# A change to a kernel

A Trainium2 kernel in raw Bass for eight cores. Each change is traced through the code before it is run; then its result is given, and at the end why.

## The inputs

The reference program's inputs, by name, type and shape, before any split over the cores:

~~~text
L0_attn_a_x: float32 [8, 2048, 1024]
L0_attn_a_Wq: float32 [1024, 1024]
L0_attn_a_Wk: float32 [1024, 1024]
L0_attn_a_Wv: float32 [1024, 1024]
L0_attn_b_norm1_w: float32 [1024]
L0_attn_b_Wq: float32 [1024, 1024]
L0_attn_b_Wk: float32 [1024, 1024]
L0_attn_b_Wv: float32 [1024, 1024]
L0_attn_b_beta_w: float32 [1024, 1]
L0_attn_b_beta_b: float32 [1]
L0_attn_b_Wo: float32 [1024, 1024]
L0_attn_b_alpha_logit: float32 [1024]
L0_attn_b_norm2_w: float32 [1024]
L0_attn_b_w_gate: float32 [1024, 2048]
L0_attn_b_w_up: float32 [1024, 2048]
L0_attn_b_w_down: float32 [2048, 1024]
L0_ffn_w_router: float32 [1024]
L0_ffn_W1: float32 [1024, 4096]
L0_ffn_b1: float32 [4096]
L0_ffn_W2: float32 [4096, 1024]
L0_ffn_b2: float32 [1024]
~~~

## The kernel

This version passes the check below. Parts that the changes do not touch are left out, as marked.

~~~python
import numpy as np
import ml_dtypes
from contextlib import ExitStack
import concourse.bass as bass
import concourse.mybir as mybir
from concourse.bass_utils import run_bass_kernel_spmd
F32 = mybir.dt.float32
BF16 = mybir.dt.bfloat16
I32 = mybir.dt.int32
AF = mybir.ActivationFunctionType
ALU = mybir.AluOpType
AX = mybir.AxisListType.X
BF = ml_dtypes.bfloat16
P = 128
B = 8
T = 2048
D = 1024
HID = 2048
FF = 4096
GAMMA = 0.96875
C2 = 256
NT = T // P
# ... lines 23 to 33 stand in the diff
    c['ident16'] = np.eye(P, dtype=np.float32).astype(BF)
    c['ident32'] = np.eye(P, dtype=np.float32)
    c['ones32'] = np.ones((P, P), dtype=np.float32)
    jj = np.arange(P)[:, None]
    ii = np.arange(P)[None, :]
    c['mask_jle'] = (jj <= ii).astype(np.float32).astype(BF)
    c['mask_gt'] = (jj > ii).astype(np.float32).astype(BF)
    c['mask_jlt'] = (jj < ii).astype(np.float32).astype(BF)
    c['ones16'] = np.ones((P, 1), dtype=np.float32).astype(BF)
    tok = np.arange(P)[:, None] + P * np.arange(NT)[None, :]
    c['nlater'] = (T - 1 - tok).astype(np.float32)
    c['tokbig'] = (2 * T + tok).astype(np.float32)
    c['lane16'] = np.tile(np.arange(P, dtype=np.float32), (P, 1)).astype(BF)
    perm = np.zeros((P, 32), dtype=np.float32)
    perm[:, 0:8] = np.arange(8)
    perm[:, 8:15] = P * np.arange(1, 8)
    perm[:, 15:31] = P * np.arange(NT)
    perm[:, 31] = np.arange(P)
# ... lines 52 to 59 stand in the diff
    [('ab_m_lst', 3)],
# ... lines 61 to 68 stand in the diff
    [('a_wvdiag', 1), ('ab_asig', 1), ('ab_m_htr', 16)],
    [('a_wvmm', 1), ('ab_hem', 16), ('ab_m_hev', 16)],
    [('a_ld0', 128), ('ab_htr', 16), ('ab_m_rstd', 4)],
    [('a_ld1', 128), ('ab_hev', 16), ('ab_m_ms', 5)],
# ... lines 73 to 79 left out
    [('a_ownln', 16), ('ab_kev', 32)],
    [('a_owntr', 16), ('ab_dgmm', 4)],
    [('a_ownev', 16), ('ab_ssv', 1)],
    [('a_qmm', 16), ('ab_P0', 4)],
# ... lines 84 to 92 stand in the diff
    [('a_mmm', 16), ('ab_invCe', 24)],
    [('a_scan', 16), ('ab_MT', 1)],
    [('a_dots', 12)],
    [('a_prod', 14), ('ab_tmm0', 36)],
# ... lines 97 to 100 left out
    [('a_xlast', 32)],
# ... lines 102 to 187 left out
    [('ab_xst3', 16)],
    [('zrow', 16)],
    [('v0_ldw1', 64), ('v1_ldw1', 64)],
    [('v0_ldw2', 64), ('v1_ldw2', 64)],
# ... lines 192 to 198 stand in the diff
class Mem:
    def __init__(self, nc, es):
        self.nc = nc
        self.es = es
    def sb(self, name, shape, dtype):
        return self.es.enter_context(self.nc.sbuf_tensor(name, list(shape), dtype))
    def ps(self, name, shape, dtype=F32):
        return self.es.enter_context(self.nc.psum_tensor(name, list(shape), dtype))
# ... lines 207 to 213 stand in the diff
    cD = {}
    for nm, arr in consts.items():
        dt = BF16 if arr.dtype == BF else F32
        cD[nm] = nc.dram_tensor('c_' + nm, list(arr.shape), dt, kind='ExternalInput').ap()
    out = nc.dram_tensor('out', [T, D], F32, kind='ExternalOutput').ap()
    sel_dram = nc.dram_tensor('sel_dram', [T, SELW // 2], F32)
    y_dram = nc.dram_tensor('y_dram', [T, D], F32)
    upd_dram = nc.dram_tensor('upd_dram', [T // 2 + 1, D], F32)
    cD['zrow'] = nc.dram_tensor('c_zrow', [1, D], F32, kind='ExternalInput').ap()
# ... lines 223 to 231 stand in the diff
    for line in SIGNALS:
        h = b.es.enter_context(nc.semaphore(line[0][0]))
        base = 0
# ... lines 235 to 237 left out
    def sem(name):
        return handles[name]
    def at(name, count):
        return bases[name] + count
# ... lines 242 to 246 left out
    x_tok = b.sb('x_tok', (P, NT * D), F32)
    cS = {}
    for nm, arr in consts.items():
        dt = BF16 if arr.dtype == BF else F32
        cS[nm] = b.sb('cs_' + nm, arr.shape, dt)
# ... lines 252 to 260 left out
    w_sel = b.sb('w_sel', (P, 8), F32)
    fb1_s = b.sb('fb1_s', (P, FF // P), F32)
    mv = b.sb('a_mv', (P, 2 * B * NT), F32)
# ... lines 264 to 276 stand in the diff
    arena = (nc.sbuf_base + 31) // 32 * 32
    def at_kib(name, shape, dtype, kib):
        return nc.alloc_sbuf_tensor_at(name, list(shape), dtype, offset=arena + int(kib * 1024))
# ... lines 280 to 305 left out
    def stage_psum(name):
        es_ps = ExitStack()
        pa = [es_ps.enter_context(nc.psum_tensor(f'{name}_a{i}', [P, 512], F32)) for i in range(6)]
        pr = es_ps.enter_context(nc.psum_tensor(f'{name}_r', [P, 1024], F32))
        es_ps.close()
# ... lines 311 to 314 left out
    def center_router(v, r_bc):
        v.tensor_reduce(out=m_red[:, 0:1], in_=r_bc[:, :], axis=AX, op=ALU.add)
# ... lines 317 to 321 left out
    def router_dot_tile(v, inv, tt, i):
        ii = v.scalar_tensor_tensor(out=dot_scrs[inv][i % 2], in0=x_tok[:, tt * D:(tt + 1) * D], scalar=1.0, in1=r_bcs[inv][:, :],
                                    op0=ALU.mult, op1=ALU.mult, accum_out=m_dot[:, tt:tt + 1])
# ... lines 325 to 327 left out
    def emit_attn_a():
        wv32 = at_kib('wv32', (P, ND * D), F32, 0)
# ... lines 330 to 332 left out
        x_last = at_kib('x_last', (P, 2 * D), F32, 48)
        ring = at_kib('ring', (P, 2 * NSLOT * D), F32, 48)
        wvd = at_kib('wvd', (P, D), F32, 32)
        s_fm = at_kib('s_fm', (P, 2 * T), F32, 32)
        decay = at_kib('decay', (P, T), F32, 100)
        wvs_bc = at_kib('wvs_bc', (P, D), F32, 112)
        ownln = at_kib('ownln', (P, D), BF16, 116)
# ... lines 340 to 354 stand in the diff
        es_ps.close()
        y_fm3 = y_fm[:, :].rearrange('p (dt t) -> p dt t', dt=ND)
        def x_tile(n):
            slot = n % (2 * NSLOT)
# ... lines 359 to 396 stand in the diff
            g.reg_mov(bc2_reg, T - 1)
            g.reg_mov(bcz_reg, T // 2)
            for nm in consts:
                g.dma_start(out=cS[nm][:, :], in_=cD[nm]).then_inc(sem('ld_c'), 16)
# ... lines 401 to 419 stand in the diff
            g.dma_start(out=r_bcs[0][:, :], in_=wD['f_router'][0, :].partition_broadcast(P)).then_inc(sem('v0_ldr'), 16)
            g.dma_start(out=b2_bcs[0][:, :], in_=wD['fb2'][0, :].partition_broadcast(P)).then_inc(sem('v0_ldb2'), 16)
            g.dma_start(out=fb1_s[:, :], in_=wD['fb1']).then_inc(sem('ld_fb1'), 16)
            def state_product(c, side):
                tt = c + side * (NT // 2)
                sc = s_fm[:, (c % 2) * T:(c % 2 + 1) * T]
                g.tensor_tensor(out=x_tok[:, tt * D:(tt + 1) * D], in0=x_tok[:, tt * D:(tt + 1) * D],
                                in1=sc[:, side::2], op=ALU.mult).then_inc(sem('a_prod'), 1)
            def add_x(i):
                c, side = divmod(i, 2)
                tt = c + side * (NT // 2)
# ... lines 431 to 437 stand in the diff
                for side in range(2):
                    if c + side >= 2:
                        g.wait_ge(sem('a_dots'), at('a_dots', 2 * (c - 1) + side))
                    state_product(c, side)
                    add_x(2 * c + side)
            g.wait_ge(sem('a_mmm'), at('a_mmm', 2 * ND))
            fill_rows(g, 0)
            g.wait_ge(sem('a_xsum'), at('a_xsum', 2))
            g.dma_start(out=mod_buf[0]['w1'][:, :].rearrange('p (k n) -> p k n', k=ND),
# ... lines 447 to 508 stand in the diff
                c, side = divmod(i, 2)
                tt = c + side * (NT // 2)
                if i >= NT - 2:
# ... lines 512 to 516 left out
                s.activation(out=scr_s[:, 0:D], in_=x_tok[:, tt * D:(tt + 1) * D], func=AF.Identity, scale=1.0 / (32.0 * D),
                             accum_out=ag2[:, 2 * tt:2 * tt + 1])
                s.drain()
                s.activation(out=scr_s[:, D:2 * D], in_=x_tok[:, tt * D:(tt + 1) * D], func=AF.Square, scale=-1.0 / 32.0,
                             bias=ag2[:, 2 * tt:2 * tt + 1], accum_out=ag2[:, 2 * tt + 1:2 * tt + 2]).then_inc(sem('a_tstat'), 1)
        @blk.tensor
        def attn_a_tensor(t):
            t.wait_ge(sem('ld_c'), at('ld_c', total('ld_c')))
            t.wait_ge(sem('a_wvdiag'), at('a_wvdiag', 1))
            for dt in range(ND):
                ii = t.matmul(qps[:, dt * P:(dt + 1) * P], lhsT=cS['ones32'][:, :], rhs=wvd[:, dt * P:(dt + 1) * P],
# ... lines 528 to 552 stand in the diff
                if tt == 0:
                    t.wait_ge(sem('a_wq'), at('a_wq', 16))
                    t.wait_ge(sem('a_coef'), at('a_coef', 1))
                else:
                    t.wait_ge(sem('a_qev'), at('a_qev', tt))
                t.wait_ge(sem('a_ownev'), at('a_ownev', tt + 1))
                for h in range(2):
                    for dt in range(ND):
                        ii = t.matmul(qps[:, h * 512:(h + 1) * 512], lhsT=ownfm[:, dt * P:(dt + 1) * P],
                                      rhs=wq16[:, dt * D + h * 512:dt * D + (h + 1) * 512],
                                      start=(dt == 0), stop=(dt == ND - 1))
# ... lines 564 to 584 stand in the diff
                        ii = t.matmul(mps[c % 2][:, nq * 512:(nq + 1) * 512], lhsT=wk16[:, dt * D + c * P:dt * D + (c + 1) * P],
                                      rhs=y_fm[:, dt * T + nq * 512:dt * T + (nq + 1) * 512],
                                      start=(dt == 0), stop=(dt == ND - 1))
# ... lines 588 to 591 left out
            t.wait_ge(sem('a_yev'), at('a_yev', NT - 1))
            k_products(0, (0, 1)).then_inc(sem('a_mmm'), 1)
            k_products(0, (2,))
            t.wait_ge(sem('a_yev'), at('a_yev', NT))
            k_products(0, (3,)).then_inc(sem('a_mmm'), 1)
            t.wait_ge(sem('a_qev'), at('a_qev', NT))
            for c in range(1, ND):
                if c >= 2:
                    t.wait_ge(sem('a_scan'), at('a_scan', 2 * (c - 1)))
                k_products(c, (0, 1)).then_inc(sem('a_mmm'), 1)
# ... lines 602 to 672 stand in the diff
                ii = v.tensor_scalar(out=wvd[:, dt * P:(dt + 1) * P], in0=cS['ident32'][:, :], scalar1=wvs_col[:, dt:dt + 1],
                                     scalar2=None, op0=ALU.mult)
            ii.then_inc(sem('a_wvdiag'), 1)
            v.wait_ge(sem('a_wvmm'), at('a_wvmm', 1))
            v.tensor_reduce(out=wvs_mean, in_=qps[:, :], axis=AX, op=ALU.add)
# ... lines 678 to 694 stand in the diff
            v.memset(decay[:, 0:2], 0.0)
            v.memset(decay[:, 2:HT + 2], GAMMA)
            v.drain()
            def router_dot(i):
                c, side = divmod(i, 2)
                tt = c + side * (NT // 2)
# ... lines 701 to 719 left out
            v.wait_ge(sem('a_xlast'), at('a_xlast', 32))
            for side in range(2):
                tt = ND - 1 + side * (NT // 2)
                v.tensor_tensor(out=x_tok[:, tt * D:(tt + 1) * D], in0=x_tok[:, tt * D:(tt + 1) * D],
                                in1=s_fm[:, T + side:2 * T:2], op=ALU.mult)
                v.drain()
                v.tensor_tensor(out=x_tok[:, tt * D:(tt + 1) * D], in0=x_tok[:, tt * D:(tt + 1) * D],
                                in1=x_last[:, side * D:(side + 1) * D], op=ALU.add).then_inc(sem('a_xsum'), 1)
# ... lines 728 to 732 left out
    def xn_block(s, tb):
# ... lines 734 to 739 left out
        for tt in range(4 * tb, 4 * tb + 4):
            s.activation(out=rows[:, tt % 4 * SELW:tt % 4 * SELW + D], in_=x_tok[:, tt * D:(tt + 1) * D], func=AF.Identity,
                         scale=st['rstd'][:, tt:tt + 1], bias=st['nmr'][:, tt:tt + 1]).then_inc(sem('v1_xn'), 1)
# ... lines 743 to 778 left out
        for tt in range(lo, hi):
# ... lines 780 to 786 left out
    def norm_sqrt(s, g):
        lo, hi = NORM_GROUPS[g]
        s.wait_ge(sem('ab_rec'), at('ab_rec', g + 1))
        s.activation(out=ab_sq8[:, 2 * lo:2 * hi], in_=ab_rec8[:, 2 * lo:2 * hi], func=AF.Sqrt).then_inc(sem('ab_sq'), 1)
# ... lines 791 to 812 left out
    def h_evict(v, tt):
        v.wait_ge(sem('ab_htr'), at('ab_htr', tt + 1))
        sb, tl = divmod(tt, 4)
        v.tensor_tensor(out=h_fm[:, sb * 4096:(sb + 1) * 4096].rearrange('p (dt t) -> p dt t', dt=ND)[:, :, tl * P:(tl + 1) * P],
                        in0=htr[tt % 2][:, :].rearrange('p (dt t) -> p dt t', dt=ND),
                        in1=n1w.unsqueeze(2).to_broadcast([P, ND, P]), op=ALU.mult).then_inc(sem('ab_hev'), 1)
    def emit_mod(inv):
# ... lines 820 to 843 left out
        es_ps = ExitStack()
# ... lines 845 to 849 left out
        es_ps = ExitStack()
# ... lines 851 to 854 left out
        def mod_gpsimd(g):
# ... lines 856 to 862 left out
            g.dma_start(out=w2[:, :].rearrange('p (k n) -> p k n', k=ND),
                        in_=wD['fW2'].rearrange('(k p) n -> p k n', p=P)[:, 0:ND, :]).then_inc(sem(V + 'ldw2'), 16)
            for q in range(1, NQ4):
                g.wait_ge(sem(V + 'h1mm'), at(V + 'h1mm', up0[q]))
                g.dma_start(out=w1[:, :].rearrange('p (k n) -> p k n', k=ND),
                            in_=wD['fW1'].rearrange('(k p) n -> p k n', p=P)[:, :, q * D:(q + 1) * D]).then_inc(sem(V + 'ldw1'), 16)
                if inv == 0 and q == 3:
                    for h in range(2):
                        g.wait_ge(sem(V + 'h2mm'), at(V + 'h2mm', 40 + 8 * h))
                        g.dma_start(out=w2[:, :].rearrange('p (k n) -> p k n', k=ND)[:, :, h * 512:(h + 1) * 512],
                                    in_=wD['fW2'].rearrange('(k p) n -> p k n', p=P)[:, q * ND:(q + 1) * ND, h * 512:(h + 1) * 512]).then_inc(sem((V + 'ldw2', V + 'ldw2b')[h]), 16)
                else:
                    g.wait_ge(sem(V + 'h2mm'), at(V + 'h2mm', 16 * q))
                    g.dma_start(out=w2[:, :].rearrange('p (k n) -> p k n', k=ND),
                                in_=wD['fW2'].rearrange('(k p) n -> p k n', p=P)[:, q * ND:(q + 1) * ND, :]).then_inc(sem(V + 'ldw2'), 16)
                if inv == 0 and q == 1:
                    g.dma_start(out=bwk[:, :].rearrange('p (k n) -> p k n', k=ND), in_=wD['bWk'].rearrange('(k p) n -> p k n', p=P)).then_inc(sem('ab_wk_ld'), 16)
                    g.dma_start(out=n1w, in_=wD['b_n1']).then_inc(sem('ab_vecs'), 16)
                    g.dma_start(out=n2w, in_=wD['b_n2']).then_inc(sem('ab_vecs'), 16)
                    g.dma_start(out=alph, in_=wD['b_alpha']).then_inc(sem('ab_vecs'), 16)
                    g.dma_start(out=btw, in_=wD['b_betaw']).then_inc(sem('ab_vecs'), 16)
                    g.dma_start(out=swv_tmp[0:1, 0:1], in_=wD['b_betab']).then_inc(sem('ab_vecs'), 16)
                if inv == 0 and q == 2:
                    g.wait_ge(sem(V + 'h2ev'), at(V + 'h2ev', 16))
                    g.dma_start(out=bwv[:, :].rearrange('p (k n) -> p k n', k=ND), in_=wD['bWv'].rearrange('(k p) n -> p k n', p=P)).then_inc(sem('ab_wv_ld'), 16)
# ... lines 888 to 908 left out
        def mod_sync(s):
# ... lines 910 to 915 left out
            if inv == 0:
                for rt in range(8):
# ... lines 918 to 920 left out
                    s.dma_start(out=upd_dram.ap()[1 + rt * P:1 + (rt + 1) * P, :], in_=acc[:, rt * D:(rt + 1) * D]).then_inc(sem(V + f'upd{rt % 2}'), 16)
# ... lines 922 to 930 left out
        def mod_vector(v):
# ... lines 932 to 953 left out
            def rank_step(J):
# ... lines 955 to 957 left out
                c0 = J % 2 * T
# ... lines 959 to 965 left out
            def rank_late():
# ... lines 967 to 971 left out
                for J in range(NT - 4, NT):
                    jl = J - (NT - 4)
                    ii = v.scalar_tensor_tensor(out=cmp_[:, (4 * jl + jl) * P:(4 * jl + jl + 1) * P], in0=bc[:, J * P:(J + 1) * P],
                                                scalar=m_score[:, J:J + 1], in1=cS['mask_gt'][:, :], op0=ALU.is_ge, op1=ALU.mult,
                                                accum_out=m_a2[:, J:J + 1])
# ... lines 977 to 1081 left out
        def mod_scalar(s):
# ... lines 1083 to 1092 left out
            for tt in range(NT if inv == 0 else 0):
                s.activation(out=xn[:, tt * SELW:tt * SELW + D], in_=x_tok[:, tt * D:(tt + 1) * D], func=AF.Identity,
                             scale=st['rstd'][:, tt:tt + 1], bias=st['nmr'][:, tt:tt + 1]).then_inc(sem(V + 'xn'), 1)
            for tt in range(NT):
                s.activation(out=x_tok[:, tt * D:(tt + 1) * D], in_=x_tok[:, tt * D:(tt + 1) * D], func=AF.Identity,
                             scale=st['rstd1'][:, tt:tt + 1], bias=st['nmr'][:, tt:tt + 1]).then_inc(sem(V + 'xln'), 1)
            s.wait_ge(sem('ld_fb1'), at('ld_fb1', 16))
            for q, u, ft, r0, w in ((q, u, *unit) for q in range(NQ4) for u, unit in enumerate(ups[q])):
# ... lines 1101 to 1107 left out
                s.activation(out=h1q[:, ft * D + r0:ft * D + r0 + w], in_=h1ps[n % 4][:, 0:w], func=AF.Gelu_apprx_tanh,
                             bias=fb1_s[:, q * 8 + ft:q * 8 + ft + 1]).then_inc(sem(V + 'gelu'), 1)
                if q == 1 and u >= 8:
                    rt = u - 8
                    s.wait_ge(sem(V + 'h2ev'), at(V + 'h2ev', 2 * rt + 2))
                    s.activation(out=acc[:, rt * D:(rt + 1) * D], in_=acc[:, rt * D:(rt + 1) * D], func=AF.Identity,
                                 scale=w_sel[:, rt:rt + 1]).then_inc(sem(V + 'scl'), 1)
        @blk.tensor
        def mod_tensor(t):
# ... lines 1117 to 1150 left out
            for J in range(NT - 1, -1, -1) if inv == 0 else ():
                if J in (13, 11, 10):
                    score_rows(2 - (13, 11, 10).index(J))
                c0 = J % 2 * T
# ... lines 1155 to 1230 left out
    es_mtr.enter_context(nc.psum_tensor('ab_mpad', [P, T], F32))
# ... lines 1232 to 1235 left out
        for tt in range(lo, hi):
# ... lines 1237 to 1248 left out
    def m_normalize(s, tt):
        if tt >= 2:
            s.wait_ge(sem('ab_m_htr'), at('ab_m_htr', tt - 1))
        s.activation(out=m_rot[tt % 2][:, :], in_=x_tok[:, tt * D:(tt + 1) * D], func=AF.Identity,
                     scale=ab_rstd[:, tt:tt + 1]).then_inc(sem('ab_m_hem'), 1)
# ... lines 1254 to 1263 left out
        sb, tl = divmod(tt, 4)
# ... lines 1265 to 1267 left out
    def emit_attnb():
# ... lines 1269 to 1287 left out
        es_ps = ExitStack()
        bank = [es_ps.enter_context(nc.psum_tensor(f'ab_bank{i}', [P, 512], F32)) for i in range(8)]
        es_ps.close()
        es_ps = ExitStack()
# ... lines 1292 to 1300 left out
        def fm_sb(buf, sb, dt, lo=0, hi=512):
# ... lines 1302 to 1528 left out
        def attn_b_scalar(s):
            def h_tile(tt):
# ... lines 1531 to 1535 left out
                s.activation(out=m_rot[tt % 2][:, :], in_=x_tok[:, tt * D:(tt + 1) * D], func=AF.Identity,
                             scale=asc[:, tt:tt + 1], bias=bsc[:, tt:tt + 1]).then_inc(sem(V + 'hem'), 1)
# ... lines 1538 to 1569 left out
            for n in range(64):
                s.wait_ge(sem(V + 'pmm'), at(V + 'pmm', n + 1))
                if n < 32:
                    tt, h = divmod(n, 2)
                    ii = s.activation(out=u_tok[:, tt * D + h * 512:tt * D + (h + 1) * 512], in_=pj[n % 4][:, :], func=AF.Identity,
                                      scale=ab_kn[:, tt:tt + 1])
# ... lines 1576 to 1593 left out
            for i in range(NT):
# ... lines 1595 to 1607 left out
                s.activation(out=x_tok[:, i * D:(i + 1) * D], in_=x_tok[:, i * D:(i + 1) * D], func=AF.Identity, scale=ab_s1[:, i:i + 1],
                             bias=ab_nb[:, i:i + 1]).then_inc(sem(V + 'xl'), 1)
# ... lines 1610 to 1619 left out
        def attn_b_tensor(t):
# ... lines 1621 to 1740 left out
            def s_tile(h, c):
                side = side_of('s', h, c)
# ... lines 1743 to 1837 left out
    def emit_mlp():
# ... lines 1839 to 1842 left out
        def mlp_vector(v):
# ... lines 1844 to 1854 left out
            def block_scores(tb):
# ... lines 1856 to 1865 left out
                v.tensor_tensor(out=rank_bc[:, 12 * P:T].rearrange('p (q t) -> p q t', q=4),
                                in0=cS['ident32'][:, :].unsqueeze(1).to_broadcast([P, 4, P]),
                                in1=m_score[:, lo:hi].unsqueeze(2).to_broadcast([P, 4, P]), op=ALU.mult).then_inc(sem(V + 'm_sdiag'), 1)
            def rank_early(J):
                if J % 4 == 0:
                    v.wait_ge(sem(V + 'm_bcrow'), at(V + 'm_bcrow', J // 4 + 1))
                c0 = J * (J + 1) // 2 * P
# ... lines 1873 to 1875 left out
                v.scalar_tensor_tensor(out=cmp_early[:, c0 + J * P:c0 + (J + 1) * P], in0=rank_bc[:, J * P:(J + 1) * P], scalar=m_score[:, J:J + 1],
                                       in1=cS['mask_gt'][:, :], op0=ALU.is_ge, op1=ALU.mult, accum_out=m_a2[:, J:J + 1]).then_inc(sem('v1_cmp'), 1)
# ... lines 1878 to 1915 left out
        def mlp_scalar(s):
            m_group_root(s, 14, 15)
            m_normalize(s, 14)
            for fh in range(2):
                for tb in range(NTB):
                    gidx = fh * NTB + tb
                    for ft in range(ND):
# ... lines 1923 to 1930 left out
                        if fh == 1 and tb >= 1 and ft == 6:
                            s.wait_ge(sem(V + 'm_bc'), at(V + 'm_bc', tb))
                            s.activation(out=rank_bc[:, (tb - 1) * 512:tb * 512], in_=psA[3][:, 0:512], func=AF.Identity).then_inc(sem(V + 'm_bcrow'), 1)
# ... lines 1934 to 1936 left out
            for tt in range(NT - 4, NT - 1):
# ... lines 1938 to 1944 left out
                s.activation(out=mean, in_=mean, func=AF.Identity, scale=32.0).then_inc(sem(V + 'm_lst'), 1)
# ... lines 1946 to 1993 left out
        def mlp_gpsimd(g):
            def load_gate(fh):
                g.dma_start(out=wg_buf[:, :].rearrange('p (k n) -> p k n', k=ND), in_=wD['b_gate'].rearrange('(k p) n -> p k n', p=P)[:, :, fh * D:(fh + 1) * D]).then_inc(sem(V + f'wg{fh}'), 16)
            def load_up(fh):
                g.dma_start(out=wu_buf[:, :].rearrange('p (k n) -> p k n', k=ND), in_=wD['b_up'].rearrange('(k p) n -> p k n', p=P)[:, :, fh * D:(fh + 1) * D]).then_inc(sem(V + f'wu{fh}'), 16)
            def load_down(fh):
                g.dma_start(out=wd_buf[:, :].rearrange('p (k n) -> p k n', k=ND), in_=wD['b_down'].rearrange('(k p) n -> p k n', p=P)[:, fh * ND:(fh + 1) * ND, :]).then_inc(sem(V + f'wd{fh}'), 16)
# ... lines 2001 to 2006 left out
            g.dma_start(out=r_bcs[1][:, :], in_=wD['f_router'][0, :].partition_broadcast(P)).then_inc(sem('v1_ldr'), 16)
            load_down(0)
            g.wait_ge(sem(V + 'm_ms'), at(V + 'm_ms', 5))
            g.tensor_tensor(out=ab_rstd[:, NT - 1:NT], in0=ab_ms[:, NT - 1:NT], in1=half1[:, 0:1], op=ALU.pow).then_inc(sem(V + 'm_pow'), 1)
            g.dma_start(out=mod_buf[1]['w1'][:, :].rearrange('p (k n) -> p k n', k=ND),
                        in_=wD['fW1'].rearrange('(k p) n -> p k n', p=P)[:, :, 0:D]).then_inc(sem('v1_ldw1'), 16)
            fill_rows(g, 1)
            for tt in range(NT):
# ... lines 2015 to 2025 left out
                g.dma_start(out=x_tok[:, tt * D:(tt + 1) * D], in_=y_dram[tt * P:(tt + 1) * P, :],
                            accum_op=ALU.add).then_inc(sem(V + f'pk{tt % 4}'), 16)
            for tb in range(NTB - 1):
                g.wait_ge(sem(V + 'm_rec'), at(V + 'm_rec', tb + 1))
                g.tensor_tensor(out=st['rstd'][:, 4 * tb:4 * tb + 4], in0=m_rec[:, 4 * tb:4 * tb + 4], in1=half1[:, :],
                                op=ALU.pow).then_inc(sem(V + 'm_root'), 1)
            g.wait_ge(sem(V + 'm_dmm'), at(V + 'm_dmm', total(V + 'm_dmm')))
            g.dma_start(out=b2_bcs[1][:, :], in_=wD['fb2'][0, :].partition_broadcast(P)).then_inc(sem('v1_ldb2'), 16)
# ... lines 2034 to 2037 left out
def kernel(L0_attn_a_x, L0_attn_a_Wq, L0_attn_a_Wk, L0_attn_a_Wv, L0_attn_b_norm1_w, L0_attn_b_Wq, L0_attn_b_Wk, L0_attn_b_Wv, L0_attn_b_beta_w, L0_attn_b_beta_b, L0_attn_b_Wo, L0_attn_b_alpha_logit, L0_attn_b_norm2_w, L0_attn_b_w_gate, L0_attn_b_w_up, L0_attn_b_w_down, L0_ffn_w_router, L0_ffn_W1, L0_ffn_b1, L0_ffn_W2, L0_ffn_b2):
    x = np.ascontiguousarray(np.asarray(L0_attn_a_x, dtype=np.float32))
    consts = build_consts()
# ... lines 2041 to 2044 left out
    for nm, arr in consts.items():
        common['c_' + nm] = np.ascontiguousarray(arr)
    common['c_zrow'] = np.zeros((1, D), dtype=np.float32)
# ... lines 2048 to 2054 stand in the diff
~~~

## The check

Each version is built for the chip and then run in the instruction-level simulator with its race detector on. The run must end, and the outputs must be finite and agree with the reference within bounds. A version can fail by a data race, a semaphore race, a deadlock, NaN or inf, wrong values, a read of memory that it has not written, or a refusal by the build. The simulator fills memory that was never written with NaN and refuses most reads of bytes that still belong to an earlier tile. The race detector takes semaphore waits and drains, with what follows from them, as order. Queue order serves between TensorE's matmuls and transposes, except in the row-tile case below; on another engine it does not order a compute instruction's write after an earlier compute instruction's read, whatever the distance. It also counts as data races, when nothing orders them, two engines on one PSUM bank and 32-partition quadrant, reads included; two matmuls from different row tiles of one tiling mode into one bank and quadrant; and two Pool instructions in which different Q7 cores both read or both write the same 16 partitions, the cores being counted from each operand's start partition. A wait on an engine's compute instruction covers its earlier compute instructions. Most reads of SBUF or PSUM bytes last written under another tensor's name are refused, padding included.

## Change 1, to the kernel above

~~~diff
--- before.py
+++ after.py
@@ -23,11 +23,11 @@
 ND = D // P
 NDC = T // C2
 SELW = D + 32
-DVE_STATS = (0, 4)
+QB = 4
+QT = P // QB
 NGRP = 2 * NT
 NUNIT = 4 * NT
 NSLOT = 8
-NPE = 7
 HT = T // 2
 def build_consts():
     c = {}
@@ -52,8 +52,8 @@
     c['perm'] = perm
     c['eps_ln'] = np.full((P, 1), 1e-05, dtype=np.float32)
     c['eps_rms'] = np.full((P, 1), 1e-06, dtype=np.float32)
-    mean_scale = [-1.0 if bi in DVE_STATS else -32.0 for bi in range(B)]
-    c['mean_scale'] = np.tile(np.array(mean_scale, dtype=np.float32), (P, 1))
+    c['bn_scale'] = np.tile(np.array([-1.0, D], dtype=np.float32), (P, 2))
+    c['sum32'] = np.tile(np.eye(QT, dtype=np.float32), (QB, 1))
     return c
 SIGNALS = [
     [('a_wv0', 16), ('ab_xrl0', 64), ('ab_m_dmm', 64)],
@@ -61,8 +61,8 @@
     [('a_wv1', 16), ('ab_xrl1', 64), ('ab_m_xadd', 64)],
     [('a_wq', 16), ('ab_vecs', 80), ('ab_wg0', 16)],
     [('a_wk', 16), ('ab_wv_ld', 16), ('ab_wu0', 16)],
-    [('a_wvsum_v', 1), ('ab_xrl2', 64), ('ab_m_sil', 64)],
-    [('a_wvsum_s', 1), ('ab_xrl3', 64)],
+    [('ab_xrl2', 64), ('ab_m_sil', 64)],
+    [('ab_xrl3', 64)],
     [('a_wv2', 16)],
     [('a_wv3', 16)],
     [('ab_m_hem', 16)],
@@ -84,9 +84,8 @@
     [('a_qev', 16), ('ab_wos', 1)],
     [('a_stat', 32), ('ab_pmm', 64)],
     [('a_coef', 32), ('ab_pev', 64)],
-    [('a_diag', 112), ('ab_invT', 4)],
-    [('a_ymm', 64), ('ab_invTe', 4)],
-    [('a_z', 16)],
+    [('a_diag', 32), ('ab_invT', 4)],
+    [('a_ymm', 32), ('ab_invTe', 4)],
     [('a_ysum', 16), ('ab_invA', 24)],
     [('a_ytr', 16), ('ab_invAe', 24)],
     [('a_yev', 16), ('ab_invC', 24)],
@@ -192,7 +191,7 @@
     [('v0_ldw2b', 16)],
     [('v0_ldr', 16), ('v1_ldr', 16)],
     [('v0_ldb2', 16), ('v1_ldb2', 16)],
-    [('ld_c', 224)],
+    [('ld_c', 240)],
     [('ld_fb1', 16)],
     [('ab_m_pow', 1)],
 ]
@@ -207,7 +206,8 @@
 def build_nc():
     consts = build_consts()
     nc = bass.Bass('TRN2', target_bir_lowering=False)
-    x_all = nc.dram_tensor('x_all', [B, T, D], F32, kind='ExternalInput').ap()
+    x_all = nc.dram_tensor('x_all', [B * NT, P, D], F32, kind='ExternalInput').ap()
+    x_own = nc.dram_tensor('x_own', [T, D], F32, kind='ExternalInput').ap()
     wD = {}
     for nm, shape in [('aWq', [D, D]), ('aWk', [D, D]), ('aWv', [D, D]), ('f_router', [1, D]), ('fW1', [D, FF]), ('fb1', [P, FF // P]), ('fW2', [FF, D]), ('fb2', [1, D]), ('b_n1', [P, D // P]), ('bWq', [D, D]), ('bWk', [D, D]), ('bWv', [D, D]), ('b_betaw', [P, D // P]), ('b_betab', [1, 1]), ('bWo', [D, D]), ('b_alpha', [P, D // P]), ('b_n2', [P, D // P]), ('b_gate', [D, HID]), ('b_up', [D, HID]), ('b_down', [HID, D])]:
         wD[nm] = nc.dram_tensor(nm, shape, F32, kind='ExternalInput').ap()
@@ -223,9 +223,9 @@
     es = ExitStack()
     with es:
         b = Mem(nc, es)
-        emit(b, consts, cD, wD, x_all, out, sel_dram, upd_dram, y_dram)
+        emit(b, consts, cD, wD, x_all, x_own, out, sel_dram, upd_dram, y_dram)
     return nc
-def emit(b, consts, cD, wD, x_all, out, sel_dram, upd_dram, y_dram):
+def emit(b, consts, cD, wD, x_all, x_own, out, sel_dram, upd_dram, y_dram):
     nc = b.nc
     blk = b.es.enter_context(nc.Block())
     handles, bases, totals = ({}, {}, {})
@@ -264,13 +264,11 @@
     dotw = b.sb('a_dotw', (P, B * NT), F32)
     coef = b.sb('a_coef', (P, B * NT), F32)
     inv4 = b.sb('a_inv4', (P, 4), F32)
-    aw8 = b.sb('a_aw8', (P, 2 * B), F32)
-    nbias = b.sb('a_nbias', (P, NT), F32)
-    orst = b.sb('a_orst', (P, NT), F32)
+    orst = b.sb('a_orst', (P, QB * NT), F32)
+    half4 = b.sb('a_half4', (P, QB), F32)
     onmr = b.sb('a_onmr', (P, NT), F32)
-    nmean = b.sb('a_nmean', (P, NT), F32)
     inv8 = b.sb('a_inv8', (P, B * NT), F32)
-    sbn = b.sb('a_sbn', (P, 12), F32)
+    sbn = b.sb('a_sbn', (P, 24), F32)
     bn12 = mv[:, 0:12 * NT]
     ab_v8, ab_rec8, ab_sq8 = (dotw[:, k * 2 * NT:(k + 1) * 2 * NT] for k in range(3))
     m_rec, m_score, m_dot, m_a1, m_a2, m_red, m_nb, m_cum = (coef[:, k * NT:(k + 1) * NT] for k in range(8))
@@ -340,15 +338,15 @@
         ownfm = at_kib('ownfm', (P, D), BF16, 118)
         y16 = at_kib('y16', (P, D), BF16, 120)
         scr_v = at_kib('scr_v', (P, 2 * D), BF16, 122)
-        diag = at_kib('diag', (P, B * P), F32, 126)
-        scr_s = at_kib('scr_s', (P, 3 * D), BF16, 130)
+        wsum = at_kib('wsum', (P, B * QT), F32, 126)
+        scr_s = at_kib('scr_s', (P, 4 * D), BF16, 128)
         wvs_col = yag[:, 0:ND]
         wvs_mean = yag[:, ND:ND + 1]
         es_ps = ExitStack()
         yps = [es_ps.enter_context(nc.psum_tensor(f'yps{i}', [P, D], F32)) for i in range(2)]
         qps = es_ps.enter_context(nc.psum_tensor('qps', [P, D], F32))
-        trq = es_ps.enter_context(nc.psum_tensor('trq', [P, D], BF16))
-        try_ = es_ps.enter_context(nc.psum_tensor('try', [P, D], BF16))
+        turn = es_ps.enter_context(nc.psum_tensor('turn', [P, D], BF16))
+        mps_sum = es_ps.enter_context(nc.psum_tensor('mean_sum', [P, 512], F32))
         es_ps.close()
         es_ps = ExitStack()
         mps = [es_ps.enter_context(nc.psum_tensor(f'mps{i}', [P, T], F32)) for i in range(2)]
@@ -359,38 +357,38 @@
             return ring[:, slot * D:(slot + 1) * D]
         def unit_of(n):
             return n // 2
-        def z_of(tt):
-            return x_tok[:, (NT - 2 + tt % 2) * D:(NT - 1 + tt % 2) * D]
-        def diag_no(n):
-            return n // B * NPE + n % B + 1
-        def ymm_no(u):
-            return u // 4 * 4 + u % 4 + 1
-        def diag_of(n):
-            return diag[:, n % B * P:(n % B + 1) * P]
+        def tile_of(gi, j):
+            return 4 * gi + j
+        def wsum_of(gi, j):
+            return wsum[:, (gi % 2 * 4 + j) * QT:(gi % 2 * 4 + j + 1) * QT]
+        def bn_tiles(gi):
+            if gi % 2 == 0:
+                return ()
+            return (0, 1) if gi // 2 % 4 == 3 else (0,)
         @blk.sync
         def attn_a_sync(s):
             s.dma_start(out=upd_dram.ap()[0:1, :], in_=cD['zrow']).then_inc(sem('zrow'), 16)
+            def load_unit(u):
+                k = u % NSLOT
+                s.dma_start(out=ring[:, 2 * k * D:2 * (k + 1) * D].rearrange('p (q d) -> p q d', q=2),
+                            in_=x_all[2 * u:2 * u + 2, :, :].rearrange('q p d -> p q d')).then_inc(sem(f'a_ld{k}'), 16)
+            load_unit(0)
             for h in range(4):
                 s.dma_start(out=wv32[:, 2 * h * D:2 * (h + 1) * D].rearrange('p (k n) -> p k n', k=2),
                             in_=wD['aWv'].rearrange('(k p) n -> p k n', p=P)[:, 2 * h:2 * h + 2, :]).then_inc(sem(f'a_wv{h}'), 16)
-            s.wait_ge(sem('a_wv1'), at('a_wv1', 16))
-            for u in range(NUNIT):
+            for u in range(1, NUNIT):
                 if u >= NSLOT:
                     old = u - NSLOT
-                    s.wait_ge(sem('a_ymm'), at('a_ymm', ymm_no(old)))
-                    if old % 4 == 3:
-                        s.wait_ge(sem('a_z'), at('a_z', old // 4 + 1))
-                    if old % 4 == 0:
-                        s.wait_ge(sem('a_ownln'), at('a_ownln', old // 4 + 1))
-                tt, bi = u // 4, 2 * (u % 4)
-                k = u % NSLOT
-                s.dma_start(out=ring[:, 2 * k * D:2 * (k + 1) * D].rearrange('p (q d) -> p q d', q=2),
-                            in_=x_all[bi:bi + 2, tt * P:(tt + 1) * P, :].rearrange('b p d -> p b d')).then_inc(sem(f'a_ld{k}'), 16)
-            s.wait_ge(sem('a_ymm'), at('a_ymm', ymm_no(4 * (NT - 2) + 1)))
+                    tt, g = old // 4, old % 4 // 2
+                    s.wait_ge(sem('a_ymm'), at('a_ymm', 2 * tt + g + 1))
+                    if g == 0:
+                        s.wait_ge(sem('a_ownln'), at('a_ownln', tt + 1))
+                load_unit(u)
+            s.wait_ge(sem('a_ymm'), at('a_ymm', 2 * (NT - 2) + 1))
             s.wait_ge(sem('a_ownln'), at('a_ownln', NT - 1))
             for side in range(2):
                 tt = ND - 1 + side * (NT // 2)
-                s.dma_start(out=x_last[:, side * D:(side + 1) * D], in_=x_all[0, tt * P:(tt + 1) * P, :]).then_inc(sem('a_xlast'), 16)
+                s.dma_start(out=x_last[:, side * D:(side + 1) * D], in_=x_own[tt * P:(tt + 1) * P, :]).then_inc(sem('a_xlast'), 16)
         @blk.gpsimd
         def attn_a_gpsimd(g):
             g.reg_mov(bc_reg, T // 2 - 1)
@@ -401,19 +399,31 @@
             g.wait_ge(sem('a_wvmm'), at('a_wvmm', 1))
             g.dma_start(out=wq16[:, :].rearrange('p (k n) -> p k n', k=ND),
                         in_=wD['aWq'].rearrange('(k p) n -> p k n', p=P)).then_inc(sem('a_wq'), 16)
+            g.memset(half4[:, :], 0.5)
+            g.drain()
             for gi in range(NGRP):
+                tt = gi // 2
                 g.wait_ge(sem('a_coef'), at('a_coef', gi + 1))
-                for j in range(4):
-                    n = 4 * gi + j
-                    if n % B >= NPE:
-                        continue
-                    if gi >= 2 and j % 2 == 0:
-                        g.wait_ge(sem('a_ymm'), at('a_ymm', ymm_no(unit_of(n - B))))
-                    g.tensor_scalar(out=diag_of(n), in0=cS['ident32'][:, :], scalar1=coef[:, n:n + 1], scalar2=1.0,
-                                    op0=ALU.mult, op1=ALU.mult).then_inc(sem('a_diag'), 1)
+                if gi >= 2:
+                    g.wait_ge(sem('a_ymm'), at('a_ymm', gi - 1))
+                w0 = gi % 2 * 4 * QT
+                g.tensor_tensor(out=wsum[:, w0:w0 + 4 * QT].rearrange('p (j t) -> p j t', j=4),
+                                in0=cS['sum32'][:, :].unsqueeze(1).to_broadcast([P, 4, QT]),
+                                in1=coef[:, 4 * gi:4 * gi + 4].unsqueeze(2).to_broadcast([P, 4, QT]), op=ALU.mult).then_inc(sem('a_diag'), 1)
+                if gi % 2 == 0:
+                    g.tensor_tensor(out=orst[:, QB * tt:QB * (tt + 1)], in0=inv8[:, 4 * gi:4 * gi + 4], in1=half4[:, :], op=ALU.pow)
+                    g.drain()
+                    if tt >= 1:
+                        g.wait_ge(sem('a_owntr'), at('a_owntr', tt))
+                    for j in range(QB):
+                        lanes, n = slice(QT * j, QT * (j + 1)), tile_of(gi, j)
+                        ii = g.tensor_scalar(out=ownln[lanes, :], in0=x_tile(n)[lanes, :], scalar1=mv[lanes, 2 * n:2 * n + 1],
+                                             scalar2=orst[lanes, QB * tt + j:QB * tt + j + 1], op0=ALU.add, op1=ALU.mult)
+                        if j == QB - 1:
+                            ii.then_inc(sem('a_ownln'), 1)
+                        g.drain()
                 if gi == NGRP - 2:
-                    g.wait_ge(sem('a_ymm'), at('a_ymm', ymm_no(4 * (NT - 2) + 3)))
-                    g.wait_ge(sem('a_z'), at('a_z', NT - 1))
+                    g.wait_ge(sem('a_ymm'), at('a_ymm', 2 * (NT - 2) + 2))
                     g.dma_start(out=wk16[:, :].rearrange('p (k n) -> p k n', k=ND),
                                 in_=wD['aWk'].rearrange('(k p) n -> p k n', p=P)).then_inc(sem('a_wk'), 16)
             g.wait_ge(sem('a_ytr'), at('a_ytr', NT))
@@ -431,7 +441,7 @@
                 g.wait_ge(sem('a_prod'), at('a_prod', i + 1))
                 if i >= 4:
                     g.wait_ge(sem(f'a_xadd{i % 4}'), at(f'a_xadd{i % 4}', 16 * (i // 4)))
-                g.dma_start(out=x_tok[:, tt * D:(tt + 1) * D], in_=x_all[0, tt * P:(tt + 1) * P, :],
+                g.dma_start(out=x_tok[:, tt * D:(tt + 1) * D], in_=x_own[tt * P:(tt + 1) * P, :],
                             accum_op=ALU.add).then_inc(sem(f'a_xadd{i % 4}'), 16)
             for c in range(ND - 1):
                 g.wait_ge(sem('a_scan'), at('a_scan', 2 * c + 2))
@@ -447,62 +457,29 @@
                         in_=wD['fW1'].rearrange('(k p) n -> p k n', p=P)[:, :, 0:D]).then_inc(sem('v0_ldw1'), 16)
         @blk.scalar
         def attn_a_scalar(s):
-            def stats(gi):
-                js = [j for j in range(4) if 4 * (gi % 2) + j not in DVE_STATS]
+            def stats(gi, between=None):
+                js = [j for j in range(4) if j not in bn_tiles(gi)]
                 s.drain()
                 for q, j in enumerate(js):
-                    n = 4 * gi + j
+                    n = tile_of(gi, j)
                     u = unit_of(n)
                     s.wait_ge(sem(f'a_ld{u % NSLOT}'), at(f'a_ld{u % NSLOT}', 16 * (u // NSLOT + 1)))
-                    s.activation(out=scr_s[:, q * D:(q + 1) * D], in_=x_tile(n), func=AF.Identity, scale=1.0 / (32.0 * D),
+                    s.activation(out=scr_s[:, q * D:(q + 1) * D], in_=x_tile(n), func=AF.Identity, scale=-1.0 / D,
                                  accum_out=mv[:, 2 * n:2 * n + 1])
+                if between is not None:
+                    q_evict(between)
                 s.drain()
                 for q, j in enumerate(js):
-                    n = 4 * gi + j
-                    ii = s.activation(out=scr_s[:, q * D:(q + 1) * D], in_=x_tile(n), func=AF.Square, scale=-1.0 / 32.0,
+                    n = tile_of(gi, j)
+                    ii = s.activation(out=scr_s[:, q * D:(q + 1) * D], in_=x_tile(n), func=AF.Square,
                                       bias=mv[:, 2 * n:2 * n + 1], accum_out=mv[:, 2 * n + 1:2 * n + 2])
                 ii.then_inc(sem('a_stat'), 1)
-            def own_norm(tt):
-                s.wait_ge(sem('a_coef'), at('a_coef', 2 * tt + 1))
-                s.activation(out=orst[:, tt:tt + 1], in_=inv8[:, B * tt:B * tt + 1], func=AF.Sqrt)
-                s.drain()
-                s.activation(out=onmr[:, tt:tt + 1], in_=nmean[:, tt:tt + 1], func=AF.Identity, scale=orst[:, tt:tt + 1])
-                s.drain()
-                if tt >= 1:
-                    s.wait_ge(sem('a_owntr'), at('a_owntr', tt))
-                s.activation(out=ownln[:, :], in_=x_tile(B * tt), func=AF.Identity, scale=orst[:, tt:tt + 1],
-                             bias=onmr[:, tt:tt + 1]).then_inc(sem('a_ownln'), 1)
-            def z_scale(tt):
-                n = B * tt + NPE
-                s.wait_ge(sem('a_coef'), at('a_coef', 2 * tt + 2))
-                if tt >= 2:
-                    s.wait_ge(sem('a_ysum'), at('a_ysum', tt - 1))
-                s.activation(out=z_of(tt), in_=x_tile(n), func=AF.Identity, scale=coef[:, n:n + 1]).then_inc(sem('a_z'), 1)
             def q_evict(tt):
                 s.wait_ge(sem('a_qmm'), at('a_qmm', tt + 1))
-                if tt >= NT - 2:
-                    s.wait_ge(sem('a_ysum'), at('a_ysum', tt + 1))
-                for h in range(2):
-                    ii = s.activation(out=x_tok[:, tt * D + h * 512:tt * D + (h + 1) * 512],
-                                      in_=qps[:, h * 512:(h + 1) * 512], func=AF.Identity)
-                ii.then_inc(sem('a_qev'), 1)
-            for k, dt in enumerate((2, 3, 6, 7)):
-                if dt % 2 == 0:
-                    s.wait_ge(sem(f'a_wv{dt // 2}'), at(f'a_wv{dt // 2}', 16))
-                if k == 3:
-                    s.drain()
-                ii = s.activation(out=scr_s[:, k % 3 * D:(k % 3 + 1) * D], in_=wv32[:, dt * D:(dt + 1) * D], func=AF.Identity,
-                                  accum_out=wvs_col[:, dt:dt + 1])
-            ii.then_inc(sem('a_wvsum_s'), 1)
+                s.activation(out=x_tok[:, tt * D:(tt + 1) * D], in_=qps[:, :], func=AF.Identity, scale=32.0).then_inc(sem('a_qev'), 1)
             for tt in range(NT):
-                stats(2 * tt)
-                if tt >= 1:
-                    z_scale(tt - 1)
-                if tt >= 2:
-                    q_evict(tt - 2)
+                stats(2 * tt, tt - 2 if tt >= 2 else None)
                 stats(2 * tt + 1)
-                own_norm(tt)
-            z_scale(NT - 1)
             q_evict(NT - 2)
             q_evict(NT - 1)
             for i in (*range(NT - 3), NT - 2, NT - 3, NT - 1):
@@ -528,25 +505,25 @@
                               start=True, stop=True)
             ii.then_inc(sem('a_wvmm'), 1)
             def y_rows(gi):
-                tt = gi // 2
-                if gi % 2 == 0 and tt >= 2:
+                tt, g = gi // 2, gi % 2
+                if g == 0 and tt >= 2:
                     t.wait_ge(sem('a_ysum'), at('a_ysum', tt - 1))
+                t.wait_ge(sem('a_diag'), at('a_diag', gi + 1))
+                for h in range(2):
+                    for j in range(4):
+                        t.matmul(yps[tt % 2][QT * j:QT * (j + 1), h * 512:(h + 1) * 512], lhsT=wsum_of(gi, j),
+                                 rhs=x_tile(tile_of(gi, j))[:, h * 512:(h + 1) * 512], start=(g == 0), stop=(g == 1))
                 for j in range(4):
-                    n = 4 * gi + j
-                    if n % B >= NPE:
-                        continue
-                    t.wait_ge(sem('a_diag'), at('a_diag', diag_no(n)))
-                    for h in range(2):
-                        ii = t.matmul(yps[tt % 2][:, h * 512:(h + 1) * 512], lhsT=diag_of(n),
-                                      rhs=x_tile(n)[:, h * 512:(h + 1) * 512], start=(n % B == 0), stop=(n % B == NPE - 1))
-                    if j % 2 == 1 or n % B == NPE - 1:
-                        ii.then_inc(sem('a_ymm'), 1)
+                    n = tile_of(gi, j)
+                    ii = t.matmul(mps_sum[QT * j:QT * (j + 1), tt % 2:tt % 2 + 1], lhsT=wsum_of(gi, j),
+                                  rhs=mv[:, 2 * n:2 * n + 1], start=(g == 0), stop=(g == 1))
+                ii.then_inc(sem('a_ymm'), 1)
             def own_transpose(tt):
                 t.wait_ge(sem('a_ownln'), at('a_ownln', tt + 1))
                 if tt >= 1:
-                    t.wait_ge(sem('a_ownev'), at('a_ownev', tt))
+                    t.wait_ge(sem('a_yev'), at('a_yev', tt))
                 for dt in range(ND):
-                    ii = t.transpose(out=trq[:, dt * P:(dt + 1) * P], in_=ownln[:, dt * P:(dt + 1) * P],
+                    ii = t.transpose(out=turn[:, dt * P:(dt + 1) * P], in_=ownln[:, dt * P:(dt + 1) * P],
                                      identity=cS['ident16'][:, :])
                 ii.then_inc(sem('a_owntr'), 1)
             def own_project(tt):
@@ -564,21 +541,20 @@
                 ii.then_inc(sem('a_qmm'), 1)
             def y_transpose(tt):
                 t.wait_ge(sem('a_ysum'), at('a_ysum', tt + 1))
-                if tt >= 1:
-                    t.wait_ge(sem('a_yev'), at('a_yev', tt))
+                t.wait_ge(sem('a_ownev'), at('a_ownev', tt + 1))
                 for dt in range(ND):
-                    ii = t.transpose(out=try_[:, dt * P:(dt + 1) * P], in_=y16[:, dt * P:(dt + 1) * P],
+                    ii = t.transpose(out=turn[:, dt * P:(dt + 1) * P], in_=y16[:, dt * P:(dt + 1) * P],
                                      identity=cS['ident16'][:, :])
                 ii.then_inc(sem('a_ytr'), 1)
             y_rows(0)
             for tt in range(1, NT):
+                own_transpose(tt - 1)
                 y_rows(2 * tt - 1)
-                own_transpose(tt - 1)
-                y_rows(2 * tt)
                 own_project(tt - 1)
                 y_transpose(tt - 1)
+                y_rows(2 * tt)
+            own_transpose(NT - 1)
             y_rows(2 * NT - 1)
-            own_transpose(NT - 1)
             def k_products(c, nqs):
                 for nq in nqs:
                     for dt in range(ND):
@@ -602,71 +578,59 @@
                 k_products(c, (2, 3)).then_inc(sem('a_mmm'), 1)
         @blk.vector
         def attn_a_vector(v):
-            for dt in (0, 1, 4, 5):
+            for dt in range(ND):
                 if dt % 2 == 0:
                     v.wait_ge(sem(f'a_wv{dt // 2}'), at(f'a_wv{dt // 2}', 16))
-                ii = v.tensor_reduce(out=wvs_col[:, dt:dt + 1], in_=wv32[:, dt * D:(dt + 1) * D], axis=AX, op=ALU.add)
-            ii.then_inc(sem('a_wvsum_v'), 1)
-            def tiles(gi):
-                for j in range(4):
-                    if j == 2 and gi % 2 == 1 and gi >= 3:
-                        own_evict(gi // 2 - 1)
-                        y_finish(gi // 2 - 1)
-                    n = 4 * gi + j
+                v.tensor_reduce(out=wvs_col[:, dt:dt + 1], in_=wv32[:, dt * D:(dt + 1) * D], axis=AX, op=ALU.add)
+            def dots(gi, js):
+                for j in js:
+                    n = tile_of(gi, j)
                     u = unit_of(n)
                     v.wait_ge(sem(f'a_ld{u % NSLOT}'), at(f'a_ld{u % NSLOT}', 16 * (u // NSLOT + 1)))
                     v.scalar_tensor_tensor(out=scr_v[:, j % 2 * D:(j % 2 + 1) * D], in0=x_tile(n), scalar=1.0, in1=wvs_bc[:, :],
                                            op0=ALU.mult, op1=ALU.mult, accum_out=dotw[:, n:n + 1])
-                    if 4 * (gi % 2) + j in DVE_STATS:
-                        v.bn_stats(sbn[:, 0:6], x_tile(n)[:, 0:512])
-                        v.bn_stats(sbn[:, 6:12], x_tile(n)[:, 512:1024])
-                    elif j == 1:
-                        v.drain()
-                        v.bn_aggr(mv[:, 8 * gi:8 * gi + 2], sbn[:, :])
+                    if j in bn_tiles(gi):
+                        v.bn_stats(sbn[:, 12 * j:12 * j + 6], x_tile(n)[:, 0:512])
+                        v.bn_stats(sbn[:, 12 * j + 6:12 * j + 12], x_tile(n)[:, 512:1024])
+                v.drain()
+            def bn_finish(gi):
+                js = bn_tiles(gi)
+                for j in js:
+                    n = tile_of(gi, j)
+                    v.bn_aggr(mv[:, 2 * n:2 * n + 2], sbn[:, 12 * j:12 * j + 12])
+                v.drain()
+                n0 = tile_of(gi, js[0])
+                v.tensor_tensor(out=mv[:, 2 * n0:2 * n0 + 2 * len(js)], in0=mv[:, 2 * n0:2 * n0 + 2 * len(js)],
+                                in1=cS['bn_scale'][:, 0:2 * len(js)], op=ALU.mult)
                 v.drain()
             def coefs(gi):
                 c0 = 4 * gi
                 v.wait_ge(sem('a_stat'), at('a_stat', gi + 1))
-                v.tensor_scalar(out=inv4[:, 0:4], in0=mv[:, 2 * c0 + 1:2 * c0 + 8:2], scalar1=1e-05, scalar2=None, op0=ALU.add)
-                if gi % 2 == 0:
-                    tt = gi // 2
-                    v.tensor_scalar(out=nmean[:, tt:tt + 1], in0=mv[:, 2 * c0:2 * c0 + 1], scalar1=-1.0, scalar2=None, op0=ALU.mult)
+                v.tensor_scalar(out=inv4[:, 0:4], in0=mv[:, 2 * c0 + 1:2 * c0 + 8:2], scalar1=D * 1e-05, scalar2=None, op0=ALU.add)
                 v.drain()
                 v.reciprocal(out=inv8[:, c0:c0 + 4], in_=inv4[:, 0:4])
                 v.drain()
                 v.tensor_tensor(out=coef[:, c0:c0 + 4], in0=dotw[:, c0:c0 + 4], in1=inv8[:, c0:c0 + 4],
                                 op=ALU.mult).then_inc(sem('a_coef'), 1)
-                v.drain()
-            def mean_term(tt):
-                c0 = B * tt
-                v.tensor_tensor(out=aw8[:, 0:B], in0=coef[:, c0:c0 + B], in1=cS['mean_scale'][:, :], op=ALU.mult)
-                v.drain()
-                v.scalar_tensor_tensor(out=aw8[:, B:2 * B], in0=mv[:, 2 * c0:2 * c0 + 16:2], scalar=1.0, in1=aw8[:, 0:B],
-                                       op0=ALU.mult, op1=ALU.mult, accum_out=nbias[:, tt:tt + 1])
             def own_evict(tt):
                 v.wait_ge(sem('a_owntr'), at('a_owntr', tt + 1))
                 if tt >= 1:
                     v.wait_ge(sem('a_qmm'), at('a_qmm', tt))
-                v.tensor_copy(ownfm[:, :], trq[:, :]).then_inc(sem('a_ownev'), 1)
+                v.tensor_copy(ownfm[:, :], turn[:, :]).then_inc(sem('a_ownev'), 1)
             def y_finish(tt):
-                v.wait_ge(sem('a_ymm'), at('a_ymm', ymm_no(4 * tt + 3)))
-                v.wait_ge(sem('a_z'), at('a_z', tt + 1))
+                v.wait_ge(sem('a_ymm'), at('a_ymm', 2 * tt + 2))
                 if tt >= 1:
                     v.wait_ge(sem('a_ytr'), at('a_ytr', tt))
-                v.drain()
-                for h in range(2):
-                    ii = v.scalar_tensor_tensor(out=y16[:, h * 512:(h + 1) * 512], in0=yps[tt % 2][:, h * 512:(h + 1) * 512],
-                                                scalar=nbias[:, tt:tt + 1], in1=z_of(tt)[:, h * 512:(h + 1) * 512], op0=ALU.add, op1=ALU.add)
-                ii.then_inc(sem('a_ysum'), 1)
+                v.tensor_scalar(out=y16[:, :], in0=yps[tt % 2][:, :], scalar1=mps_sum[:, tt % 2:tt % 2 + 1], scalar2=None,
+                                op0=ALU.add).then_inc(sem('a_ysum'), 1)
             def y_evict(tt):
                 v.wait_ge(sem('a_ytr'), at('a_ytr', tt + 1))
-                try3 = try_[:, :].rearrange('p (dt t) -> p dt t', dt=ND)
+                try3 = turn[:, :].rearrange('p (dt t) -> p dt t', dt=ND)
                 if tt == 0:
                     v.tensor_copy(y_fm3[:, :, 0:1], try3[:, :, 1:2])
                     v.tensor_copy(y_fm3[:, :, 1:P], try3[:, :, 1:P]).then_inc(sem('a_yev'), 1)
                 else:
                     v.tensor_copy(y_fm3[:, :, tt * P:(tt + 1) * P], try3).then_inc(sem('a_yev'), 1)
-            v.wait_ge(sem('a_wvsum_s'), at('a_wvsum_s', 1))
             v.wait_ge(sem('ld_c'), at('ld_c', total('ld_c')))
             v.drain()
             for dt in range(ND):
@@ -678,17 +642,23 @@
             v.drain()
             v.tensor_scalar(out=wvs_mean, in0=wvs_mean, scalar1=-1.0 / D, scalar2=None, op0=ALU.mult)
             v.drain()
-            v.tensor_scalar(out=wvs_bc[:, :], in0=qps[:, :], scalar1=wvs_mean, scalar2=None, op0=ALU.add)
+            v.tensor_scalar(out=wvs_bc[:, :], in0=qps[:, :], scalar1=wvs_mean, scalar2=float(D), op0=ALU.add, op1=ALU.mult)
             v.drain()
             for tt in range(NT):
-                tiles(2 * tt)
+                dots(2 * tt, (0, 1))
+                if tt >= 1:
+                    coefs(2 * tt - 1)
+                    own_evict(tt - 1)
+                dots(2 * tt, (2, 3))
+                if tt >= 1:
+                    y_finish(tt - 1)
+                dots(2 * tt + 1, (0, 1))
+                bn_finish(2 * tt + 1)
                 coefs(2 * tt)
-                if tt >= 2:
-                    y_evict(tt - 2)
-                tiles(2 * tt + 1)
-                coefs(2 * tt + 1)
-                mean_term(tt)
-            y_evict(NT - 2)
+                if tt >= 1:
+                    y_evict(tt - 1)
+                dots(2 * tt + 1, (2, 3))
+            coefs(2 * NT - 1)
             own_evict(NT - 1)
             y_finish(NT - 1)
             y_evict(NT - 1)
@@ -2048,7 +2018,12 @@
     in_maps = []
     for c in range(B):
         m = dict(common)
-        m['x_all'] = np.ascontiguousarray(np.concatenate([x[c:c + 1], x[:c], x[c + 1:]]))
+        own = x[c].reshape(NT, QB, QT, D)
+        rest = np.concatenate([x[:c], x[c + 1:]]).reshape(B - 1, NT, QB, QT, D)
+        first = np.stack([np.stack([own[:, j] if q == j else rest[q - (q > j), :, j] for q in range(QB)], axis=1) for j in range(QB)], axis=1)
+        second = rest[QB - 1:].transpose(1, 2, 0, 3, 4)
+        m['x_all'] = np.ascontiguousarray(np.stack([first, second], axis=1)).reshape(B * NT, P, D)
+        m['x_own'] = x[c]
         in_maps.append(m)
     res = run_bass_kernel_spmd(nc, in_maps, core_ids=list(range(B)))
     return np.stack([np.asarray(res.results[c]['out']) for c in range(B)], axis=0)
~~~

### Trace

1. Hunks in order.
 - Constants: `DVE_STATS` and `NPE` go, `QB=4` and `QT=32` come. `mean_scale` becomes `bn_scale` [128,4] and `sum32` [128,32].
 - `SIGNALS`: `a_wvsum_v`, `a_wvsum_s` and `a_z` go; `a_diag` and `a_ymm` become 32; `ld_c` becomes 240.
 - DRAM: `x_all` is [128,128,1024]; `x_own` is new.
 - SBUF: `aw8`, `nbias`, `nmean` go; `orst` and `sbn` grow; `half4` is new; `wsum` replaces `diag`; `scr_s` is 4*D.
 - PSUM: one `turn` replaces `trq` and `try_`; `mps_sum` is new.
 - Sync: ring loads. Pool: `wsum`, `orst`, `ownln`. ACT: statistics and `q_evict`. PE: 32-column products, shared `turn`. DVE: new order. Host: new packing.

2. Host packing. `first` stacks q inside and j outside, giving (NT,j,q,QT,D). `second` is (4,NT,j,QT,D) transposed to (NT,j,q,QT,D). Stacking on axis 1 gives tile index 8*tt+4*g+j, equal to `tile_of(2*tt+g, j)`. For j=2 the q blocks are rest0, rest1, own, rest2; group 1 holds rest3 to rest6. Each token quarter therefore meets all eight batches once, and own data sits on lanes 32j to 32j+31, exactly the `lanes` slice of Pool.

3. Arithmetic. ACT gives mv[2n] = -mean and mv[2n+1] = D*var. `bn_finish` multiplies (mean, var) by (-1, D), the same pair. `inv4` = D*(var+1e-5). `wvs_bc` carries an extra D, so `coef` = dot/(var+eps), as before. `sum32[p,t]` is 1 where p%32==t, so output row 32j+t sums four batches per group. `mps_sum` gathers coef*(-mean), the old `nbias`. `orst` = sqrt(inv8) = rstd/32, and `q_evict` multiplies by 32. The values agree.

4. Counts. The old constants number 14 (224/16); one goes and two come, so 15*16 = 240. One `a_diag` and one `a_ymm` per group gives 32 each. The last increment for `a_ownln` comes at j=3, giving 16. `a_ld{k}` receives 8 loads of 16, which is 128. No printed wait on a removed name remains.

5. Space. PSUM: `yps` 4 banks, `qps` 2, `turn` 2048 bytes = 1, `mps_sum` 1; eight in total. `wsum` is 8*32*4 = 1 KiB at 126 and `scr_s` is 8 KiB at 128 to 136, the old end. Other SBUF growth is under 300 bytes.

6. Do the 32-row products break the written bits? `yps[tt % 2][QT*j:QT*(j+1), ...]` starts at 0, 32, 64 or 96. The Trainium skill's PSUM page says that `first_mm` clears the bank only on the quadrants written, and that groups in different quadrants are independent. For j=1, h=0 the start touches bank 0 of that `yps`, quadrant 1 only. In `mps_sum`, start at g=0 also clears the bit of the other column, but the groups run 0,1,2,3 in order, so the other column is already complete. All contract over K=128, so no second row tile appears. The column position equals the output start partition, a legal form.

7. Can DVE read bank 7 or `yps` while PE writes it? `y_finish(tt)` waits `a_ymm` 2tt+2. PE then does `own_project(tt)` into `qps` and `y_transpose(tt)`, which waits `a_ysum` tt+1, before `y_rows(2*tt+2)`. For tt=0: `y_rows(1)`, wait `a_ysum` 1, then `y_rows(2)` writes column 1 of bank 7. `t.wait_ge(sem('a_ysum'), at('a_ysum', tt + 1))` closes it. The scalar pointer of `y_finish` lies in PSUM beside a PSUM `in0`; the skill's PSUM page limits tensor inputs to one and excludes pointer scalars.

8. `turn` is shared. `own_transpose(tt)` waits `a_yev` tt (eviction of y tt-1), `y_transpose(tt)` waits `a_ownev` tt+1. The bank alternates write, read, write, read. `qps`: `own_project(tt)` waits `a_qev` tt. At the end `mps[1]` covers banks 4 to 7; PE waits `a_yev` NT and `a_qev` NT before c=1. `own_project(15)` and `y_transpose(15)` are not in printed lines; they must lie in 588 to 591, and their definitions carry the waits.

9. Does the order deadlock? Trip tt=2. DVE: dots(4), `coefs(3)`, `own_evict(1)`, `y_finish(1)`, dots(5), `coefs(4)`, `y_evict(1)`. `own_evict(1)` needs `own_transpose(1)`: `a_ownln` 2 (Pool after coef 3, issued in trip 1) and `a_yev` 1 (trip 1). `y_finish(1)` needs `y_rows(3)`: `a_diag` 4, from coef 4, just issued. `y_evict(1)` needs `own_project(1)`, which needs `q_evict(0)`; ACT runs that inside `stats(4)`, which needs loads freed by `y_rows(0)`. First trip: `y_rows(0)` needs coefs(0) only. Last: `coefs(31)` follows all dots, then `own_evict(15)`. Pool at gi=30 waits `a_ymm` 30 from group 29, whose weights are already issued. No cycle.

10. Ring reuse. Unit 8 has old=0 and waits `a_ymm` 1 and `a_ownln` 1; unit 10 waits `a_ymm` 2. ACT, DVE and PE reads all precede `a_ymm` through `a_stat`, `a_coef` and `a_diag`; Pool's read precedes `a_ownln`. `x_last` covers 48 to 56 KiB, tile slots 0 and 1, last used by group 28; waits are `a_ymm` 29 and `a_ownln` 15. The offset of `wk16` is left out. Its new wait still covers everything up to group 29, as did the old one.

11. Pool cores: does `ownln[32:64]`, counted from its start partition, clash with whole-width instructions? It is served by different cores than a 128-partition operation would use there. `orst` is followed by `g.drain()`, and every j iteration ends in `g.drain()`, so adjacent slices and the next `wsum` are ordered. `half4` is drained before use. `sum32` is read after `a_coef`, which DVE signals only after waiting `ld_c`. Both scalar pointers are fp32 in SBUF. No PSUM operand appears on Pool.

12. `wsum` parity: Pool at gi waits `a_ymm` gi-1, so group gi-2 has been consumed. `ownln` waits `a_owntr` tt. `y16` waits `a_ytr` tt, `ownfm` waits `a_qmm` tt.

13. Same-engine hazards. ACT drains before each pass; `scr_s` slots 0 to 3 serve up to four tiles. The `q_evict` placed between passes touches `qps` and `x_tok` only, and the drain after it still precedes the bias reads. On DVE, each `dots` call ends in a drain, so `scr_v` halves, `sbn` and `dotw` are ordered; `bn_finish` drains after each stage; `inv4` is drained before its next write. ACT and DVE write disjoint `mv` columns. `wvs_col` is now reduced on DVE alone, followed by a drain before `wvd`.

14. Weighing. No step left an open fault. The riskiest new access is the shared bank `mps_sum`, read by DVE and rewritten by PE for the next tile; `y_transpose`'s wait on `a_ysum` closes it. Pool's partition slices are next, closed by the drain in each j iteration. What remains is builder acceptance of these operands and the left-out lines. The forecast is a pass.

Verdict before the run: it passes the check (chance of passing: 83 in 100).

### Result

The version passed the check. It also gave the right result on a Trainium2 chip.

## Why change 1 passed

A near version failed with a semaphore race:

~~~text
SemaphoreRace: DVE (I-2387) waits for semaphore $235 ld_c >= 224, which can be met by Pool (I-266) (incremented it to 16), Pool (I-267) (incremented it to 32), Pool (I-268) (incremented it to 48), Pool (I-269) (incremented it to 64), Pool (I-270) (incremented it to 80), Pool (I-271) (incremented it to 96), Pool (I-272) (incremented it to 112), Pool (I-273) (incremented it to 128), Pool (I-274) (incremented it to 144), Pool (I-275) (incremented it to 160), Pool (I-276) (incremented it to 176), Pool (I-277) (incremented it to 192), Pool (I-278) (incremented it to 208), Pool (I-279) (incremented it to 224) and also by Pool (I-267) (incremented it to 32), Pool (I-268) (incremented it to 48), Poo [cut]
~~~

From that version to this one:

~~~diff
--- before.py
+++ after.py
@@ -192,5 +192,5 @@
     [('v0_ldr', 16), ('v1_ldr', 16)],
     [('v0_ldb2', 16), ('v1_ldb2', 16)],
-    [('ld_c', 224)],
+    [('ld_c', 240)],
     [('ld_fb1', 16)],
     [('ab_m_pow', 1)],
@@ -420,5 +420,7 @@
                         ii = g.tensor_scalar(out=ownln[lanes, :], in0=x_tile(n)[lanes, :], scalar1=mv[lanes, 2 * n:2 * n + 1],
                                              scalar2=orst[lanes, QB * tt + j:QB * tt + j + 1], op0=ALU.add, op1=ALU.mult)
-                    ii.then_inc(sem('a_ownln'), 1)
+                        if j == QB - 1:
+                            ii.then_inc(sem('a_ownln'), 1)
+                        g.drain()
                 if gi == NGRP - 2:
                     g.wait_ge(sem('a_ymm'), at('a_ymm', 2 * (NT - 2) + 2))
~~~

The easiest place to break is the load of the constants. The change drops `mean_scale` and adds `bn_scale` and `sum32`, so the dictionary goes from 14 entries to 15. The loop `for nm in consts:` gives one Pool DMA each, every one with `.then_inc(sem('ld_c'), 16)`: 15 × 16 = 240. Both printed waits, on TensorE and VectorE, use `total('ld_c')`, so the declared number must grow too. `[('ld_c', 240)]` does that.

The near version kept `[('ld_c', 224)]`. Its message says that VectorE's wait for 224 can be met by I-266 to I-279, which is 14 increments, and also by a set that begins with I-267. With 15 loads in flight, any 14 reach 224, so one constant can be missing when the wait opens. At 240 all 15 are needed and only one set meets it.

The rule comes from the message, and the Trainium skill's page on DMA agrees: DMAs that share a semaphore can fill each other's count, and nothing orders them across the engines.

The second hunk adds `g.drain()` after each Pool slice of `ownln`. It orders the slices against whole-width Pool instructions that use different Q7 cores on the same partitions, a separate hazard that the message does not report. Of the rest, the shared bank `mps_sum` is a risk. `t.wait_ge(sem('a_ysum'), at('a_ysum', tt + 1))` in `y_transpose` holds back the next tile's products until VectorE has read it.

The trace in hindsight. The forecast was right. Step 4 decided the point that the near version got wrong: "one goes and two come, so 15*16 = 240", recounted and correct. Step 11 names the drain in each j iteration, which the near version also lacked. Step 6 closes its PSUM risk by quadrants and group order, steps 7 and 8 close theirs with printed waits. Step 8 rests on left-out lines for `own_project(15)` and `y_transpose(15)` ("they must lie in 588 to 591"), and step 10 on the unprinted offset of `wk16`. The result settles for the simulator that the build accepts the operands and that those left-out places hold; the chip run was reported right separately.

To carry over. When a change adds or removes entries of a table that is loaded in a loop on one semaphore, recount entries times 16 and compare that with the declared total on which the waits rest.
